# A change to a kernel

A Trainium2 kernel in raw Bass. Each change is traced through the code before it is run; then its result is given, and at the end why.

## The inputs

From the reference program:

~~~python
kernel_name = 'mk_adaln_ffn_d1_seqx_r8_3888e0'
~~~

The reference program's inputs, by name, type and shape:

~~~text
x: float32 [8, 128, 256]
cond_2048: float32 [8, 256]
L0_cond_Wq: float32 [128, 128]
L0_cond_Wk: float32 [128, 128]
L0_cond_Wv: float32 [128, 128]
L0_cond_b: float32 [1]
L0_ffn_w_gate: float32 [1024, 256]
L0_ffn_w_up: float32 [1024, 256]
L0_ffn_w_down: float32 [256, 1024]
L0_ffn_ln_weight: float32 [1024]
~~~

## The kernel

This version passes the check below. Parts that the changes do not touch are left out, as marked.

~~~python
import concourse.bass as bass
from concourse import mybir
from contextlib import ExitStack
B, C, T = 8, 128, 256
NH, DH = 16, 8
I = 1024
P = 128
NHP = NH // 2
QT = T // P
SLOTS = 7
SCALE = 1.0 / DH ** 0.5
NEG = 1.0e30
EPS = 1e-5
RMS_EPS = 1e-6
QMAX = 127.0
MAGIC = 12582912.0
NP_RING = 6
def adaln_ffn_kernel(nc, x, cond, wqT, wkT, wvT, att_b, wgT, wuT, wdT, ln_w, out):
    f32 = mybir.dt.float32
    bf16 = mybir.dt.bfloat16
    ALU = mybir.AluOpType
    ACT = mybir.ActivationFunctionType
    AX = mybir.AxisListType
    k_scr = nc.dram_tensor("k_scr", (B, SLOTS, 2, DH, NHP * T), bf16).ap()
    q_scr = nc.dram_tensor("q_scr", (B, SLOTS, 2, DH, NHP * T), bf16).ap()
    ctx = ExitStack()
    with ctx:
        def sb(name, shape, dt):
            return ctx.enter_context(nc.sbuf_tensor(name, shape, dt))
        def pb(name, shape, dt):
            return ctx.enter_context(nc.psum_tensor(name, shape, dt))
        def sem(name):
            return ctx.enter_context(nc.semaphore(name))
        x_sb = sb("x_sb", [P, B, T], f32)
        mask_bc = sb("mask_bc", [P, B, T], f32)
        mask8 = sb("mask8", [B, T], f32)
        b8 = sb("b8", [B, 1], f32)
        bias_t = sb("bias_t", [B, 4, T], f32)
        bias_parts = sb("bias_parts", [B, 3, T], bf16)
        ones8 = sb("ones8", [B, 1, T], bf16)
        zeros8 = sb("zeros8", [B, 1, T], bf16)
        wqk_sb = sb("wqk_sb", [P, 2, C], f32)
        wv_sb = sb("wv_sb", [P, C], f32)
        ident_f = sb("ident_f", [P, P], f32)
        ident_b = sb("ident_b", [P, P], bf16)
        ones_f = sb("ones_f", [P, P], f32)
        qk_f = sb("qk_f", [P, 2, T], f32)
        qk_r = sb("qk_r", [P, 2, T], f32)
        parts = sb("parts", [P, 2, 2, 3, T], bf16)
        k_st = [sb(f"k_st{r}", [P, NHP, T], bf16) for r in range(3)]
        q_bd = [sb(f"q_bd{r}", [P, 2, NHP, T], bf16) for r in range(3)]
        v_pad = [sb(f"v_pad{r}", [P, QT, NH, 32], f32) for r in range(3)]
# ... lines 53 to 66 left out
        w_f = sb("w_f", [P, 3, 2048], f32)
        w_q = sb("w_q", [P, 3, 2048], bf16)
        w_junk = sb("w_junk", [P, 2048], f32)
        w_abs = sb("w_abs", [P, 3], f32)
# ... lines 71 to 73 left out
        ln_bc = sb("ln_bc", [P, I], f32)
# ... lines 75 to 84 left out
        half_neg = sb("half_neg", [P, 1], f32)
# ... lines 86 to 101 left out
        y_ps = bank[2]
        misc = bank[3]
        misc_b = misc[:, :].bitcast(bf16)
        consts_in = sem("consts_in")
        x_in = [sem(f"x_in{r}") for r in range(2)]
        w_in = sem("w_in")
        mask_in = sem("mask_in")
        const_rows = sem("const_rows")
        scr_in = [sem(f"scr_in{r}") for r in range(2)]
        stack_in = [sem(f"stack_in{r}") for r in range(3)]
        nm_in = [sem(f"nm_in{r}") for r in range(2)]
        out_done = [sem(f"out_done{r}") for r in range(2)]
        zeroed = sem("zeroed")
        v_zeroed = sem("v_zeroed")
        ident_ready = sem("ident_ready")
        bias_step = sem("bias_step")
        small_const = sem("small_const")
        abs_done = sem("abs_done")
# ... lines 120 to 123 left out
        qk_copied = sem("qk_copied")
        k_masked = sem("k_masked")
        hi_ready = sem("hi_ready")
        parts_step = sem("parts_step")
# ... lines 128 to 164 left out
        LAG = 3
        FIRST, LAST = -4, B + 1
        def has(b):
            return 0 <= b < B
        block = ctx.enter_context(nc.Block())
        @block.sync
        def _(sp):
            sp.dma_start(x_sb[:, 0, :], x[0]).then_inc(x_in[0], 16)
            sp.dma_start(wqk_sb[:, 0, :], wqT).then_inc(consts_in, 16)
            sp.dma_start(wqk_sb[:, 1, :], wkT).then_inc(consts_in, 16)
            sp.dma_start(mask8[:, :], cond).then_inc(mask_in, 16)
            sp.dma_start(b8[:, :], att_b.partition_broadcast(B)).then_inc(mask_in, 16)
            sp.dma_start(x_sb[:, 1:B, :], x[1:B].rearrange("b c t -> c b t")).then_inc(x_in[1], 16)
            sp.dma_start(mask_bc[:, :, :].rearrange("p b t -> p (b t)"),
                         cond.rearrange("b t -> (b t)").partition_broadcast(P)).then_inc(consts_in, 16)
            sp.dma_start(wv_sb[:, :], wvT).then_inc(consts_in, 16)
            sp.wait_ge(small_const, 2)
            sp.wait_ge(bias_step, 8)
            for i in range(2):
                for part in range(3):
                    sp.dma_start(k_scr[:, SLOTS - 1, i, part].rearrange("b (h t) -> b h t", t=T),
                                 bias_parts[:, part:part + 1, :].to_broadcast([B, NHP, T])).then_inc(const_rows, 16)
                for scr, r0, r1, src in ((k_scr, 3, 6, ones8), (k_scr, 6, 8, zeros8),
                                         (q_scr, 0, 3, ones8), (q_scr, 3, 8, zeros8)):
                    sp.dma_start(scr[:, SLOTS - 1, i, r0:r1].rearrange("b r (h t) -> b (r h) t", t=T),
                                 src[:, :, :].to_broadcast([B, (r1 - r0) * NHP, T])).then_inc(const_rows, 16)
            def load_stacks(b):
                sp.wait_ge(scr_in[b % 2], 96 * (b // 2 + 1))
                if b == 0:
                    sp.wait_ge(const_rows, 14 * 16)
                    sp.wait_ge(zeroed, 6)
                if b >= 3:
                    sp.wait_ge(t_ready, 16 * (b - 2))
                for i in range(2):
                    sp.dma_start(q_bd[b % 3][64 * i:64 * i + 8 * SLOTS, i].rearrange("p h t -> p (h t)"),
                                 q_scr[b, :, i]).then_inc(stack_in[b % 3], 16)
                    sp.dma_start(k_st[b % 3][64 * i:64 * i + 8 * SLOTS].rearrange("p h t -> p (h t)"),
                                 k_scr[b, :, i]).then_inc(stack_in[b % 3], 16)
            def load_max_rows(b, tau):
                g = 2 * b + tau
                sp.wait_ge(nm_rows_ready, g + 1)
                for i in range(2):
                    sp.dma_start(q_bd[b % 3][64 * i + 51:64 * i + 54, i, 4 * tau:4 * tau + 4, :],
                                 nm_rows[12 * i:12 * i + 12, g % 2, :]).then_inc(nm_in[g % 2], 16)
            def store_parts(b):
                sp.wait_ge(parts_step, 3 * (b + 1))
                for scr, side in ((q_scr, 0), (k_scr, 1)):
                    src = parts[:, b % 2, side]
                    if side == 0:
                        lots = ((0, 3, src[:, 0:1, :].to_broadcast([P, 3, T])),
                                (3, 5, src[:, 1:2, :].to_broadcast([P, 2, T])), (5, 6, src[:, 2:3, :]))
                    else:
                        lots = ((0, 3, src[:, 0:3, :]), (3, 5, src[:, 0:2, :]), (5, 6, src[:, 0:1, :]))
                    for s0, s1, rows in lots:
                        sp.dma_start(scr[b, s0:s1].rearrange("s i d (h t) -> (i d h) s t", t=T), rows)\
                          .then_inc(scr_in[b % 2], 16)
            for n in range(FIRST, LAST + 1):
                if has(n):
                    load_max_rows(n, 1)
                if has(n + 2):
                    load_stacks(n + 2)
                if has(n + 3):
                    store_parts(n + 3)
                if has(n + 1):
                    load_max_rows(n + 1, 0)
            for b in range(B):
                sp.wait_ge(o_ready, b + 1)
                sp.dma_start(out[b], o_sb[:, b % 2, :]).then_inc(out_done[b % 2], 16)
            for r in range(2):
                sp.wait_ge(out_done[r], 16 * (B // 2))
        @block.gpsimd
        def _(pool):
            pool.memset(ones8[:, :, :], 1.0).then_inc(small_const, 1)
            pool.memset(zeros8[:, :, :], 0.0).then_inc(small_const, 1)
            for r in range(3):
                pool.memset(k_st[r][:, :, :].bitcast(f32), 0.0).then_inc(zeroed, 1)
            pool.memset(ones_f[:, :], 1.0).then_inc(small_const, 1)
            pool.memset(half_neg[:, :], -0.5).then_inc(small_const, 1)
            pool.memset(ident_f[:, :], 0.0).then_inc(ident_ready, 1)
            pool.memset(ident_b[:, :], 0.0).then_inc(ident_ready, 1)
            pool.wait_ge(ident_ready, 2)
            for m in (ident_f, ident_b):
                pool.affine_select(out=m[:, :], in_=m[:, :], compare_op=ALU.not_equal, fill=1.0,
                                   base=0, pattern=[[-1, P]], channel_multiplier=1).then_inc(ident_ready, 1)
            pool.dma_start(w_f[:, 0, :].rearrange("p (a n) -> p a n", a=2),
                           wgT.rearrange("(a p) n -> p a n", p=P)).then_inc(w_in, 16)
            pool.dma_start(w_f[:, 1, :].rearrange("p (a n) -> p a n", a=2),
                           wuT.rearrange("(a p) n -> p a n", p=P)).then_inc(w_in, 16)
            pool.dma_start(w_f[:, 2, :].rearrange("p (a n) -> p a n", a=8),
                           wdT.rearrange("(a p) n -> p a n", p=P)).then_inc(w_in, 16)
            pool.dma_start(ln_bc[:, :], ln_w.partition_broadcast(P)).then_inc(w_in, 16)
            for r in range(3):
                pool.memset(v_pad[r][:, :, :, :], 0.0).then_inc(v_zeroed, 1)
            def negate_maxes(b, tau):
                g = 2 * b + tau
                m = maxes[:, b % 2, tau, :].rearrange("p (a h) -> p a h", h=4)
                part = [nm_parts[:, :, :, k, :].rearrange("p q i h -> p (q i) h") for k in range(3)]
                r = [nm_t[:, k, :].rearrange("p (a h) -> p a h", h=4) for k in range(2)]
                pool.wait_ge(s_maxed, 8 * b + 4 * tau + 4)
                if g:
                    pool.wait_ge(nmT_ready, g)
                pool.tensor_scalar(part[0], m, -1.0, 1.0, ALU.mult, ALU.mult).then_inc(nm_step, 1)
                pool.wait_ge(nm_step, 5 * g + 1)
                pool.tensor_tensor(r[0], m, part[0], ALU.add).then_inc(nm_step, 1)
                pool.wait_ge(nm_step, 5 * g + 2)
                pool.tensor_scalar(part[1], r[0], -1.0, 1.0, ALU.mult, ALU.mult).then_inc(nm_step, 1)
                pool.wait_ge(nm_step, 5 * g + 3)
                pool.tensor_tensor(r[1], r[0], part[1], ALU.add).then_inc(nm_step, 1)
                pool.wait_ge(nm_step, 5 * g + 4)
                pool.tensor_scalar(part[2], r[1], -1.0, 1.0, ALU.mult, ALU.mult).then_inc(nm_step, 1)
            def round_y(b):
                pool.wait_ge(ym_ready, b + 1)
                if b:
                    pool.wait_ge(yqT_ready, b)
                pool.tensor_scalar(y_q[:, :], y_m[:, :], 1.0, -MAGIC, ALU.mult, ALU.add).then_inc(yq_ready, 1)
            def split_parts(b):
                lot = parts[:, b % 2]
                pool.wait_ge(hi_ready, b + 1)
                if b:
                    pool.wait_ge(parts_step, 3 * b)
                pool.tensor_tensor(qk_r[:, :, :], qk_f[:, :, :], lot[:, :, 0, :], ALU.subtract).then_inc(parts_step, 1)
                pool.wait_ge(parts_step, 3 * b + 1)
                pool.tensor_scalar(lot[:, :, 1, :], qk_r[:, :, :], 1.0, 1.0, ALU.mult, ALU.mult).then_inc(parts_step, 1)
                pool.wait_ge(parts_step, 3 * b + 2)
                pool.tensor_tensor(lot[:, :, 2, :], qk_r[:, :, :], lot[:, :, 1, :], ALU.subtract)\
                    .then_inc(parts_step, 1)
            def quantize_weights(step):
                m, k = divmod(step, 3)
                if k == 0:
                    pool.wait_ge(wscale_step, 3)
                    pool.wait_ge(abs_done, 3)
                    pool.tensor_scalar(w_f[:, m, :], w_f[:, m, :], w_mean[:, m:m + 1], w_neg[:, m:m + 1], ALU.min, ALU.max)\
                        .then_inc(wq_step, 1)
                elif k == 1:
                    pool.wait_ge(wq_step, step)
                    pool.tensor_scalar(w_f[:, m, :], w_f[:, m, :], w_inv[:, m:m + 1], MAGIC, ALU.mult, ALU.add).then_inc(wq_step, 1)
                else:
                    pool.wait_ge(wq_step, step)
                    pool.tensor_scalar(w_q[:, m, :], w_f[:, m, :], 1.0, -MAGIC, ALU.mult, ALU.add).then_inc(wq_step, 1)
            weight_steps = {1: (0,), 2: (1,), 3: (2,), 4: (3,), 5: (4, 5), 6: (6, 7), 7: (8,)}
            for n in range(FIRST, LAST + 1):
                if has(n):
                    negate_maxes(n, 1)
                if has(n - 2):
                    round_y(n - 2)
                if has(n + 3):
                    split_parts(n + 3)
                if has(n + 1):
                    negate_maxes(n + 1, 0)
                for step in weight_steps.get(n, ()):
                    quantize_weights(step)
                if has(n + 4):
                    b = n + 4
                    pool.wait_ge(qk_copied, b + 1)
                    if b == 0:
                        pool.wait_ge(consts_in, 64)
                    pool.tensor_tensor(qk_f[:, 1, :], qk_f[:, 1, :], mask_bc[:, b, :], ALU.mult).then_inc(k_masked, 1)
            pool.wait_ge(w_in, 64)
            def weight_hidden(u):
                b, f = divmod(u, 2)
                pool.wait_ge(hid_done, u + 1)
                if b >= 2:
                    pool.wait_ge(hm_done, b - 1)
                pool.tensor_tensor(hw[:, b % 2, 512 * f:512 * f + 512], hid[:, b % 2, f, :],
                                   ln_bc[:, 512 * f:512 * f + 512], ALU.mult).then_inc(hw_done, 1)
            def hidden_rms(b):
                c = slice(b, b + 1)
                pool.wait_ge(sq_done, b + 1)
                pool.tensor_scalar(h_ms[:, c], h_ssq[:, c], u_sq[:, c], RMS_EPS, ALU.mult, ALU.add).then_inc(hs_pool, 1)
                pool.wait_ge(hs_pool, 4 * b + 1)
                pool.tensor_tensor(h_rs[:, c], h_ms[:, c], half_neg[:, :], ALU.pow).then_inc(hs_pool, 1)
                pool.wait_ge(hs_pool, 4 * b + 2)
                pool.tensor_scalar(h_lim[:, c], h_ms[:, c], h_rs[:, c], u_eps[:, c], ALU.mult, ALU.mult)\
                    .then_inc(hs_pool, 1)
                pool.tensor_tensor(h_kr[:, c], h_rs[:, c], u_down[:, c], ALU.mult).then_inc(hs_pool, 1)
            pool.wait_ge(scales_ready, 5)
            for b in range(B + 1):
# ... lines 342 to 348 left out
        def _(act):
            def exponentials(t):
                act.wait_ge(t_ready, t + 1)
                if t >= NP_RING:
                    act.wait_ge(pv_done, (t - NP_RING) // 2 + 1)
                act.activation(probs[:, t % NP_RING].rearrange("p i t -> p (i t)"), t_ps[t % 2][:, :],
                               ACT.Exp, scale=SCALE).then_inc(exp_done, 1)
# ... lines 356 to 363 left out
            def place_values(b):
# ... lines 365 to 371 left out
                for s in range(2):
                    act.activation(dst[:, :, s, 9 * s:9 * s + DH], vv[:, :, s, :], ACT.Copy).then_inc(v_padded, 1)
                act.wait_ge(v_padded, 2 * b + 2)
                act.sem_inc(misc_free, 1)
            def copy_max_rows(b, tau):
                g = 2 * b + tau
                act.wait_ge(nmT_ready, g + 1)
                if g >= 2:
                    act.wait_ge(nm_in[g % 2], 32 * (g // 2))
                act.activation(nm_rows[:, g % 2, :], misc_b[0:24, 0:QT * P], ACT.Copy).then_inc(nm_rows_ready, 1)
                act.wait_ge(nm_rows_ready, g + 1)
                act.sem_inc(misc_free, 1)
            def copy_y_ints(b):
                act.wait_ge(yqT_ready, b + 1)
                act.activation(ffn_x[:, :, b, :], misc_b[:, 0:T].rearrange("p (a c) -> p a c", a=QT), ACT.Copy)\
                    .then_inc(ffn_x_ready, 1)
                act.wait_ge(ffn_x_ready, b + 1)
                act.sem_inc(misc_free, 1)
            def copy_qk(b):
                act.wait_ge(qk_ready, b + 1)
                if b:
                    act.wait_ge(parts_step, 3 * b - 2)
                act.activation(qk_f[:, :, :].rearrange("p a t -> p (a t)"), misc[:, :], ACT.Copy)\
                    .then_inc(qk_copied, 1)
                act.wait_ge(qk_copied, b + 1)
                act.sem_inc(misc_free, 1)
            def high_parts(b):
                act.wait_ge(k_masked, b + 1)
                if b >= 2:
                    act.wait_ge(scr_in[b % 2], 96 * (b // 2))
                act.activation(parts[:, b % 2, :, 0, :], qk_f[:, :, :], ACT.Copy).then_inc(hi_ready, 1)
            def sum_weights():
                act.wait_ge(w_in, 64)
                for m in range(3):
                    if m:
                        act.wait_ge(abs_done, m)
                    act.activation(w_junk[:, :], w_f[:, m, :], ACT.Abs, accum_out=w_abs[:, m:m + 1])\
                        .then_inc(abs_done, 1)
            for n in range(FIRST, LAST + 1):
                if n == 0:
                    sum_weights()
                for k in range(8):
                    pair = 8 * n + k - LAG
                    ongoing = 0 <= pair < 8 * B
# ... lines 416 to 434 left out
                        copy_max_rows(n + 1, 0)
                    if ongoing:
                        exponentials(2 * pair + 1)
                    if k == 1 and has(n + 3):
                        high_parts(n + 3)
            def silu_unit(u):
                b, f = divmod(u, 2)
                act.wait_ge(gu_ready, u + 1)
                if u >= 2:
                    act.wait_ge(hid_done, u - 1)
                act.activation(silu_g[:, f, :], s_ps[:, f, 0].rearrange("p a t -> p (a t)"), ACT.Silu,
                               scale=g_scale[:, b:b + 1]).then_inc(silu_done, 1)
            def square_hidden(b):
                act.wait_ge(hid_done, 2 * b + 2)
                if b:
                    act.wait_ge(sq_done, b)
                act.activation(hid_sq[:, :], hid[:, b % 2].rearrange("p f n -> p (f n)"), ACT.Square,
                               accum_out=h_ssq[:, b:b + 1]).then_inc(sq_done, 1)
            def round_hidden(b):
                act.wait_ge(hm_done, b + 1)
                if b >= 2:
                    act.wait_ge(hT_ready, b - 1)
                act.activation(h_q[:, b % 2, :], h_m[:, b % 2, :], ACT.Copy, bias=-MAGIC).then_inc(hq_done, 1)
            def copy_hidden_t(b):
                act.wait_ge(hT_ready, b + 1)
                if b >= 2:
                    act.wait_ge(down_ready, b - 1)
                act.activation(h_T[:, b % 2].rearrange("p a t -> p (a t)"), t_ps[b % 2][:, :].bitcast(bf16), ACT.Copy)\
                    .then_inc(hT_copied, 1)
# ... lines 464 to 474 left out
                    copy_hidden_t(b - 3)
        @block.vector
        def _(dve):
            for r in range(3):
                dve.memset(q_bd[r][:, :, :, :].rearrange("p i h t -> p (i h t)").bitcast(f32), 0.0)\
                   .then_inc(zeroed, 1)
            dve.wait_ge(mask_in, 32)
            dve.tensor_scalar(bias_t[:, 0, :], mask8[:, :], 1.0, NEG, ALU.subtract, ALU.mult).then_inc(bias_step, 1)
            dve.wait_ge(bias_step, 1)
            dve.scalar_tensor_tensor(out=bias_t[:, 1, :], in0=mask8[:, :], scalar=b8[:, 0:1], in1=bias_t[:, 0, :],
                                     op0=ALU.mult, op1=ALU.add).then_inc(bias_step, 1)
            dve.wait_ge(bias_step, 2)
            dve.tensor_scalar(bias_t[:, 0, :], bias_t[:, 1, :], 1.0 / SCALE, None, ALU.mult).then_inc(bias_step, 1)
            dve.wait_ge(bias_step, 3)
            dve.tensor_copy(bias_parts[:, 0, :], bias_t[:, 0, :]).then_inc(bias_step, 1)
            dve.wait_ge(bias_step, 4)
            dve.tensor_tensor(bias_t[:, 2, :], bias_t[:, 0, :], bias_parts[:, 0, :], ALU.subtract).then_inc(bias_step, 1)
            dve.wait_ge(bias_step, 5)
            dve.tensor_copy(bias_parts[:, 1, :], bias_t[:, 2, :]).then_inc(bias_step, 1)
            dve.wait_ge(bias_step, 6)
            dve.tensor_tensor(bias_t[:, 3, :], bias_t[:, 2, :], bias_parts[:, 1, :], ALU.subtract).then_inc(bias_step, 1)
            dve.wait_ge(bias_step, 7)
            dve.tensor_copy(bias_parts[:, 2, :], bias_t[:, 3, :]).then_inc(bias_step, 1)
            dve.wait_ge(v_zeroed, 3)
            for r in range(3):
                ones_at = v_pad[r][:, :, :, :].rearrange("p k (a s) n -> p (k a) s n", s=2)
                for s in range(2):
                    dve.memset(ones_at[:, :, s, 9 * s + DH:9 * s + DH + 1], 1.0).then_inc(small_const, 1)
            def mean_weights():
                dve.wait_ge(wsum_ready, 1)
                dve.tensor_scalar(w_mean[:, :], misc[:, 0:3], 1.0 / (I * T), EPS, ALU.mult, ALU.max)\
                   .then_inc(wscale_step, 1)
                dve.wait_ge(wscale_step, 1)
                dve.sem_inc(misc_free, 1)
                dve.reciprocal(w_inv[:, :], w_mean[:, :]).then_inc(wscale_step, 1)
                dve.tensor_scalar(w_neg[:, :], w_mean[:, :], -1.0, None, ALU.mult).then_inc(wscale_step, 1)
            for n in range(FIRST, LAST + 1):
                for k in range(8):
                    if n == 0 and k == 6:
                        mean_weights()
                    if k == 6 and has(n - 1):
                        b = n - 1
# ... lines 517 to 520 left out
                        for s in range(2):
                            dve.reciprocal(y_rec[:, :, :, s], y4[:, :, :, 9 * s + DH]).then_inc(yn_step, 1)
                        dve.wait_ge(yn_step, 4 * b + 2)
                        yo = y_n[:, :, :].rearrange("p q (t j s d) -> p (q t) j s d", j=4, s=2, d=DH)
                        for s in range(2):
                            dve.tensor_tensor(yo[:, :, :, s, :], y4[:, :, :, 9 * s:9 * s + DH],
                                              y_rec[:, :, :, s:s + 1].to_broadcast([P, 4, 4, DH]),
                                              ALU.mult).then_inc(yn_step, 1)
                        dve.wait_ge(yn_step, 4 * b + 4)
                        dve.sem_inc(misc_free, 1)
                    if k == 0 and has(n - 2):
# ... lines 532 to 536 left out
                        dve.tensor_scalar(y_step[:, b:b + 1], y_amax[:, b:b + 1], EPS, 1.0 / QMAX,
                                          ALU.max, ALU.mult).then_inc(yq_scale, 1)
                        dve.wait_ge(yq_scale, 3 * b + 2)
                        dve.reciprocal(y_qs[:, b:b + 1], y_step[:, b:b + 1]).then_inc(yq_scale, 1)
# ... lines 541 to 567 left out
            def hidden_maximum(b):
                dve.wait_ge(hw_done, 2 * b + 2)
                dve.tensor_reduce(h_amax[:, b:b + 1], hw[:, b % 2, :], AX.X, ALU.max, apply_absolute_value=True)\
                   .then_inc(amax_done, 1)
# ... lines 572 to 590 left out
            def add_residual(b):
# ... lines 592 to 595 left out
                dve.scalar_tensor_tensor(out=o_sb[:, b % 2, :], in0=bank[2 + b % 2][:, 0:T], scalar=h_os[:, b:b + 1],
                                         in1=x_sb[:, b, :], op0=ALU.mult, op1=ALU.add).then_inc(o_ready, 1)
            for b in range(B + 4):
                if b < B:
# ... lines 600 to 613 left out
        def _(pe):
            held = [0]
            def take_misc():
                if held[0]:
                    pe.wait_ge(misc_free, held[0])
                held[0] += 1
            def add_weight_sums():
                take_misc()
                pe.wait_ge(small_const, 4)
                pe.wait_ge(abs_done, 3)
                pe.matmul(misc[:, 0:3], ones_f[:, :], w_abs[:, :], start=True, stop=True).then_inc(wsum_ready, 1)
            def project_qk(b):
                take_misc()
                pe.wait_ge(x_in[min(b, 1)], 16)
                if b == 0:
                    pe.wait_ge(consts_in, 64)
                for side in range(2):
                    last = pe.matmul(misc[:, side * T:side * T + T], wqk_sb[:, side, :], x_sb[:, b, :],
                                     start=True, stop=True)
                last.then_inc(qk_ready, 1)
            def project_v(b):
                take_misc()
                for kt in range(QT):
                    last = pe.matmul(misc[:, kt * C:kt * C + C], x_sb[:, b, kt * P:kt * P + P], wv_sb[:, :],
                                     start=True, stop=True)
                last.then_inc(v_ready, 1)
# ... lines 640 to 654 left out
            def scores_t(pair, e):
# ... lines 656 to 664 left out
                pe.matmul(t_ps[t % 2][:, :].rearrange("p (i t) -> p i t", i=2), k_st[b % 3][:, hp, kt * P:kt * P + P],
                          q_bd[b % 3][:, :, hp, :], start=True, stop=True).then_inc(t_ready, 1)
            def values(pair):
                b, w = divmod(pair, 8)
                v, kt = divmod(w, 2)
                tau, s = divmod(v, 2)
                pe.wait_ge(exp_done, 2 * pair + 2)
                if w == 0:
                    pe.wait_ge(v_padded, 2 * b + 2)
                    pe.wait_ge(small_const, 10)
                    if b:
                        pe.wait_ge(y_raw_ready, b)
                for e in range(2):
# ... lines 678 to 684 left out
            def transpose_maxes(b, tau):
                g = 2 * b + tau
                take_misc()
                pe.wait_ge(ident_ready, 4)
                pe.wait_ge(nm_step, 5 * g + 5)
                for qt in range(QT):
                    last = pe.transpose(misc_b[0:24, qt * P:qt * P + P],
                                        nm_parts[:, qt].rearrange("p i k h -> p (i k h)"), ident_b[:, :])
                last.then_inc(nmT_ready, 1)
            def y_to_positions(b):
                take_misc()
                pe.wait_ge(y_raw_ready, b + 1)
                for qt in range(QT):
                    for tau in range(2):
                        a = 2 * qt + tau
                        last = pe.transpose(misc[:, a * P:a * P + P], y_raw[:, tau, qt * P:qt * P + P], ident_f[:, :])
                last.then_inc(yT_ready, 1)
            def y_to_channels(b):
                take_misc()
                pe.wait_ge(yn_step, 4 * b + 4)
                for qt in range(QT):
                    last = pe.transpose(misc[:, qt * P:qt * P + P], y_n[:, qt, :], ident_f[:, :])
                last.then_inc(ync_ready, 1)
            def y_ints_to_positions(b):
                take_misc()
                pe.wait_ge(yq_ready, b + 1)
                for tt in range(QT):
                    last = pe.transpose(misc_b[:, tt * P:tt * P + P], y_q[:, tt * P:tt * P + P], ident_b[:, :])
                last.then_inc(yqT_ready, 1)
            for n in range(FIRST, LAST + 1):
                for k in range(8):
# ... lines 716 to 730 left out
                        project_v(n + 1)
                    if k == 6 and has(n - 1):
                        y_to_positions(n - 1)
                    if k == 6 and n == 0:
                        add_weight_sums()
                    if k == 7 and has(n + 1):
                        transpose_maxes(n + 1, 0)
# ... lines 738 to 743 left out
            def gate_and_up(u):
                b, f = divmod(u, 2)
                if u == 0:
                    pe.wait_ge(wq_step, 9)
                    pe.wait_ge(ffn_x_ready, B)
                    pe.wait_ge(s_maxed, 8 * B)
                if u >= 2:
                    pe.wait_ge(hid_done, u - 1)
                for m in range(2):
                    for a in range(QT):
                        last = pe.matmul(s_ps[:, f, m].rearrange("p a t -> p (a t)"), ffn_x[:, a, b, :],
                                         w_q[:, m, a * I + 512 * f:a * I + 512 * f + 512],
                                         start=(a == 0), stop=(a == QT - 1))
                last.then_inc(gu_ready, 1)
            def transpose_hidden(b):
                pe.wait_ge(hq_done, b + 1)
                if b >= 2:
                    pe.wait_ge(hT_copied, b - 1)
                dst = t_ps[b % 2][:, :].bitcast(bf16)
                for c in range(8):
                    last = pe.transpose(dst[:, c * P:c * P + P], h_q[:, b % 2, c * P:c * P + P], ident_b[:, :])
                last.then_inc(hT_ready, 1)
# ... lines 766 to 779 left out
                    gate_and_up(2 * b + 1)
                if has(b - 2):
                    transpose_hidden(b - 2)
_INS = ["x", "cond", "wqT", "wkT", "wvT", "att_b", "wgT", "wuT", "wdT", "ln_w"]
def kernel(x, cond_2048, L0_cond_Wq, L0_cond_Wk, L0_cond_Wv, L0_cond_b, L0_ffn_w_gate, L0_ffn_w_up,
           L0_ffn_w_down, L0_ffn_ln_weight):
    import numpy as np
    import concourse.bacc as bacc
    from concourse.bass_utils import run_bass_kernel_spmd as run
    def by_row_order(w):
        w = np.asarray(w).reshape(2, 2, 2, 2, DH, C)
        return np.ascontiguousarray(w.transpose(5, 1, 4, 0, 3, 2).reshape(C, C))
    def t(w):
        return np.ascontiguousarray(np.asarray(w).T)
    given = [np.ascontiguousarray(x), np.ascontiguousarray(cond_2048), by_row_order(L0_cond_Wq),
             by_row_order(L0_cond_Wk), t(L0_cond_Wv), np.ascontiguousarray(L0_cond_b), t(L0_ffn_w_gate),
             t(L0_ffn_w_up), t(L0_ffn_w_down), np.ascontiguousarray(L0_ffn_ln_weight)]
    nc = bacc.Bacc("TRN2", target_bir_lowering=False, num_devices=1)
    arrays, args = {}, []
    for name, a in zip(_INS, given):
        arrays["in_" + name] = a
        args.append(nc.dram_tensor("in_" + name, a.shape, mybir.dt.from_np(a.dtype), kind="ExternalInput").ap())
    out = nc.dram_tensor("out_0", (B, C, T), mybir.dt.float32, kind="ExternalOutput").ap()
    adaln_ffn_kernel(nc, *args, out)
    return run(nc, [arrays], core_ids=[0]).results[0]["out_0"]
~~~

## The check

Each version is built for the chip and then run in the instruction-level simulator with its race detector on. The run must end, and the outputs must be finite and agree with the reference within bounds. A version can fail by a data race, a semaphore race, a deadlock, NaN or inf, wrong values, a read of memory that it has not written, or a refusal by the build. The simulator fills memory that was never written with NaN and refuses most reads of bytes that still belong to an earlier tile.

## Change 1, to the kernel above

~~~diff
--- before.py
+++ after.py
@@ -15,7 +15,7 @@
 QMAX = 127.0
 MAGIC = 12582912.0
 NP_RING = 6
-def adaln_ffn_kernel(nc, x, cond, wqT, wkT, wvT, att_b, wgT, wuT, wdT, ln_w, out):
+def adaln_ffn_kernel(nc, x, cond, wqkT, wvT, att_b, wgT, wuT, wdT, ln_w, out):
     f32 = mybir.dt.float32
     bf16 = mybir.dt.bfloat16
     ALU = mybir.AluOpType
@@ -102,16 +102,23 @@
         y_ps = bank[2]
         misc = bank[3]
         misc_b = misc[:, :].bitcast(bf16)
-        consts_in = sem("consts_in")
-        x_in = [sem(f"x_in{r}") for r in range(2)]
-        w_in = sem("w_in")
+        wqk_in = sem("wqk_in")
+        wv_in = sem("wv_in")
+        x_in = [sem(f"x_in{r}") for r in range(3)]
+        mask_bc_in = [sem(f"mask_bc_in{r}") for r in range(3)]
+        w_in = [sem(f"w_in{m}") for m in range(3)]
+        ln_in = sem("ln_in")
         mask_in = sem("mask_in")
+        rows_cleared = sem("rows_cleared")
         const_rows = sem("const_rows")
+        bias_rows_done = sem("bias_rows_done")
         scr_in = [sem(f"scr_in{r}") for r in range(2)]
         stack_in = [sem(f"stack_in{r}") for r in range(3)]
         nm_in = [sem(f"nm_in{r}") for r in range(2)]
         out_done = [sem(f"out_done{r}") for r in range(2)]
-        zeroed = sem("zeroed")
+        q_zeroed = sem("q_zeroed")
+        k_zeroed = sem("k_zeroed")
+        ones_at_side = sem("ones_at_side")
         v_zeroed = sem("v_zeroed")
         ident_ready = sem("ident_ready")
         bias_step = sem("bias_step")
@@ -166,33 +173,35 @@
         FIRST, LAST = -4, B + 1
         def has(b):
             return 0 <= b < B
+        def store_bias(queue, i, done):
+            queue.wait_ge(bias_step, 9)
+            for part in range(3):
+                queue.dma_start(k_scr[:, SLOTS - 1, i, part].rearrange("b (h t) -> b h t", t=T),
+                                bias_parts[:, part:part + 1, :].to_broadcast([B, NHP, T])).then_inc(done, 16)
         block = ctx.enter_context(nc.Block())
         @block.sync
         def _(sp):
-            sp.dma_start(x_sb[:, 0, :], x[0]).then_inc(x_in[0], 16)
-            sp.dma_start(wqk_sb[:, 0, :], wqT).then_inc(consts_in, 16)
-            sp.dma_start(wqk_sb[:, 1, :], wkT).then_inc(consts_in, 16)
+            def load_inputs(r, b0, b1):
+                sp.dma_start(x_sb[:, b0:b1, :], x[b0:b1].rearrange("b c t -> c b t")).then_inc(x_in[r], 16)
+                sp.dma_start(mask_bc[:, b0:b1, :].rearrange("p b t -> p (b t)"),
+                             cond[b0:b1].rearrange("b t -> (b t)").partition_broadcast(P)).then_inc(mask_bc_in[r], 16)
             sp.dma_start(mask8[:, :], cond).then_inc(mask_in, 16)
             sp.dma_start(b8[:, :], att_b.partition_broadcast(B)).then_inc(mask_in, 16)
-            sp.dma_start(x_sb[:, 1:B, :], x[1:B].rearrange("b c t -> c b t")).then_inc(x_in[1], 16)
-            sp.dma_start(mask_bc[:, :, :].rearrange("p b t -> p (b t)"),
-                         cond.rearrange("b t -> (b t)").partition_broadcast(P)).then_inc(consts_in, 16)
-            sp.dma_start(wv_sb[:, :], wvT).then_inc(consts_in, 16)
-            sp.wait_ge(small_const, 2)
-            sp.wait_ge(bias_step, 8)
+            sp.dma_start(x_sb[:, 0, :], x[0]).then_inc(x_in[0], 16)
+            sp.dma_start(wqk_sb[:, :, :].rearrange("p a c -> p (a c)"), wqkT).then_inc(wqk_in, 16)
+            sp.dma_start(mask_bc[:, 0, :], cond[0].partition_broadcast(P)).then_inc(mask_bc_in[0], 16)
+            sp.wait_ge(rows_cleared, 32)
             for i in range(2):
-                for part in range(3):
-                    sp.dma_start(k_scr[:, SLOTS - 1, i, part].rearrange("b (h t) -> b h t", t=T),
-                                 bias_parts[:, part:part + 1, :].to_broadcast([B, NHP, T])).then_inc(const_rows, 16)
-                for scr, r0, r1, src in ((k_scr, 3, 6, ones8), (k_scr, 6, 8, zeros8),
-                                         (q_scr, 0, 3, ones8), (q_scr, 3, 8, zeros8)):
-                    sp.dma_start(scr[:, SLOTS - 1, i, r0:r1].rearrange("b r (h t) -> b (r h) t", t=T),
-                                 src[:, :, :].to_broadcast([B, (r1 - r0) * NHP, T])).then_inc(const_rows, 16)
+                sp.dma_start(q_scr[:, SLOTS - 1, i, 0:3].rearrange("b r (h t) -> b (r h) t", t=T),
+                             ones8[:, :, :].to_broadcast([B, 3 * NHP, T])).then_inc(const_rows, 16)
             def load_stacks(b):
                 sp.wait_ge(scr_in[b % 2], 96 * (b // 2 + 1))
                 if b == 0:
-                    sp.wait_ge(const_rows, 14 * 16)
-                    sp.wait_ge(zeroed, 6)
+                    sp.wait_ge(const_rows, 5 * 16)
+                    sp.wait_ge(bias_rows_done, 3 * 16)
+                if b < 3:
+                    sp.wait_ge(q_zeroed, b + 1)
+                    sp.wait_ge(k_zeroed, b + 1)
                 if b >= 3:
                     sp.wait_ge(t_ready, 16 * (b - 2))
                 for i in range(2):
@@ -207,24 +216,37 @@
                     sp.dma_start(q_bd[b % 3][64 * i + 51:64 * i + 54, i, 4 * tau:4 * tau + 4, :],
                                  nm_rows[12 * i:12 * i + 12, g % 2, :]).then_inc(nm_in[g % 2], 16)
             def store_parts(b):
-                sp.wait_ge(parts_step, 3 * (b + 1))
-                for scr, side in ((q_scr, 0), (k_scr, 1)):
-                    src = parts[:, b % 2, side]
-                    if side == 0:
-                        lots = ((0, 3, src[:, 0:1, :].to_broadcast([P, 3, T])),
-                                (3, 5, src[:, 1:2, :].to_broadcast([P, 2, T])), (5, 6, src[:, 2:3, :]))
+                q, k = parts[:, b % 2, 0], parts[:, b % 2, 1]
+                for ready, stage in ((hi_ready, b + 1), (parts_step, 3 * b + 2), (parts_step, 3 * b + 3)):
+                    if b == 0 and stage == 2:
+                        store_bias(sp, 0, const_rows)
+                    sp.wait_ge(ready, stage)
+                    if ready is hi_ready:
+                        lots = ((q_scr, 0, 3, q[:, 0:1, :].to_broadcast([P, 3, T])), (k_scr, 5, 6, k[:, 0:1, :]))
+                    elif stage == 3 * b + 2:
+                        lots = ((q_scr, 3, 5, q[:, 1:2, :].to_broadcast([P, 2, T])), (k_scr, 3, 5, k[:, 0:2, :]))
                     else:
-                        lots = ((0, 3, src[:, 0:3, :]), (3, 5, src[:, 0:2, :]), (5, 6, src[:, 0:1, :]))
-                    for s0, s1, rows in lots:
+                        lots = ((q_scr, 5, 6, q[:, 2:3, :]), (k_scr, 0, 3, k[:, 0:3, :]))
+                    for scr, s0, s1, rows in lots:
                         sp.dma_start(scr[b, s0:s1].rearrange("s i d (h t) -> (i d h) s t", t=T), rows)\
                           .then_inc(scr_in[b % 2], 16)
             for n in range(FIRST, LAST + 1):
                 if has(n):
                     load_max_rows(n, 1)
+                if 0 <= n < 3:
+                    sp.dma_start(w_f[:, n, :].rearrange("p (a n) -> p a n", a=(2, 2, 8)[n]),
+                                 (wgT, wuT, wdT)[n].rearrange("(a p) n -> p a n", p=P)).then_inc(w_in[n], 16)
+                if n == 3:
+                    sp.dma_start(ln_bc[:, :], ln_w.partition_broadcast(P)).then_inc(ln_in, 16)
                 if has(n + 2):
                     load_stacks(n + 2)
+                if n == -2:
+                    load_inputs(2, 3, B)
+                    sp.dma_start(wv_sb[:, :], wvT).then_inc(wv_in, 16)
                 if has(n + 3):
                     store_parts(n + 3)
+                if n == -3:
+                    load_inputs(1, 1, 3)
                 if has(n + 1):
                     load_max_rows(n + 1, 0)
             for b in range(B):
@@ -236,25 +258,43 @@
         def _(pool):
             pool.memset(ones8[:, :, :], 1.0).then_inc(small_const, 1)
             pool.memset(zeros8[:, :, :], 0.0).then_inc(small_const, 1)
-            for r in range(3):
-                pool.memset(k_st[r][:, :, :].bitcast(f32), 0.0).then_inc(zeroed, 1)
-            pool.memset(ones_f[:, :], 1.0).then_inc(small_const, 1)
-            pool.memset(half_neg[:, :], -0.5).then_inc(small_const, 1)
+            pool.wait_ge(small_const, 2)
+            for scr, src in ((q_scr, zeros8), (k_scr, ones8)):
+                pool.dma_start(scr[:, SLOTS - 1].rearrange("b i r (h t) -> b (i r h) t", t=T),
+                               src[:, :, :].to_broadcast([B, 2 * DH * NHP, T])).then_inc(rows_cleared, 16)
+            pool.memset(k_st[0][:, :, :].bitcast(f32), 0.0).then_inc(k_zeroed, 1)
+            pool.wait_ge(mask_in, 32)
+            pool.tensor_scalar(bias_t[:, 0, :], mask8[:, :], -1.0, NEG, ALU.add, ALU.mult).then_inc(bias_step, 1)
+            pool.tensor_scalar(bias_t[:, 1, :], mask8[:, :], b8[:, 0:1], 1.0, ALU.mult, ALU.mult).then_inc(bias_step, 1)
+            pool.wait_ge(bias_step, 2)
+            pool.tensor_tensor(bias_t[:, 2, :], bias_t[:, 0, :], bias_t[:, 1, :], ALU.add).then_inc(bias_step, 1)
+            pool.wait_ge(bias_step, 3)
+            pool.tensor_scalar(bias_t[:, 0, :], bias_t[:, 2, :], 1.0 / SCALE, 1.0, ALU.mult, ALU.mult)                .then_inc(bias_step, 1)
+            pool.wait_ge(bias_step, 4)
+            pool.tensor_scalar(bias_parts[:, 0, :], bias_t[:, 0, :], 1.0, 1.0, ALU.mult, ALU.mult)                .then_inc(bias_step, 1)
+            pool.wait_ge(bias_step, 5)
+            pool.tensor_tensor(bias_t[:, 1, :], bias_t[:, 0, :], bias_parts[:, 0, :], ALU.subtract)                .then_inc(bias_step, 1)
+            pool.wait_ge(bias_step, 6)
+            pool.tensor_scalar(bias_parts[:, 1, :], bias_t[:, 1, :], 1.0, 1.0, ALU.mult, ALU.mult)                .then_inc(bias_step, 1)
+            pool.wait_ge(bias_step, 7)
+            pool.tensor_tensor(bias_t[:, 3, :], bias_t[:, 1, :], bias_parts[:, 1, :], ALU.subtract)                .then_inc(bias_step, 1)
+            pool.wait_ge(bias_step, 8)
+            pool.tensor_scalar(bias_parts[:, 2, :], bias_t[:, 3, :], 1.0, 1.0, ALU.mult, ALU.mult)                .then_inc(bias_step, 1)
+            pool.wait_ge(rows_cleared, 32)
+            store_bias(pool, 1, bias_rows_done)
+            pool.memset(ident_b[:, :], 0.0).then_inc(ident_ready, 1)
             pool.memset(ident_f[:, :], 0.0).then_inc(ident_ready, 1)
-            pool.memset(ident_b[:, :], 0.0).then_inc(ident_ready, 1)
             pool.wait_ge(ident_ready, 2)
-            for m in (ident_f, ident_b):
+            for m in (ident_b, ident_f):
                 pool.affine_select(out=m[:, :], in_=m[:, :], compare_op=ALU.not_equal, fill=1.0,
                                    base=0, pattern=[[-1, P]], channel_multiplier=1).then_inc(ident_ready, 1)
-            pool.dma_start(w_f[:, 0, :].rearrange("p (a n) -> p a n", a=2),
-                           wgT.rearrange("(a p) n -> p a n", p=P)).then_inc(w_in, 16)
-            pool.dma_start(w_f[:, 1, :].rearrange("p (a n) -> p a n", a=2),
-                           wuT.rearrange("(a p) n -> p a n", p=P)).then_inc(w_in, 16)
-            pool.dma_start(w_f[:, 2, :].rearrange("p (a n) -> p a n", a=8),
-                           wdT.rearrange("(a p) n -> p a n", p=P)).then_inc(w_in, 16)
-            pool.dma_start(ln_bc[:, :], ln_w.partition_broadcast(P)).then_inc(w_in, 16)
-            for r in range(3):
+            pool.memset(v_pad[0][:, :, :, :], 0.0).then_inc(v_zeroed, 1)
+            def prepare_rings(r):
+                pool.memset(k_st[r][:, :, :].bitcast(f32), 0.0).then_inc(k_zeroed, 1)
                 pool.memset(v_pad[r][:, :, :, :], 0.0).then_inc(v_zeroed, 1)
+                if r == 2:
+                    pool.memset(ones_f[:, :], 1.0).then_inc(small_const, 1)
+                    pool.memset(half_neg[:, :], -0.5).then_inc(small_const, 1)
             def negate_maxes(b, tau):
                 g = 2 * b + tau
                 m = maxes[:, b % 2, tau, :].rearrange("p (a h) -> p a h", h=4)
@@ -301,25 +341,27 @@
                 else:
                     pool.wait_ge(wq_step, step)
                     pool.tensor_scalar(w_q[:, m, :], w_f[:, m, :], 1.0, -MAGIC, ALU.mult, ALU.add).then_inc(wq_step, 1)
-            weight_steps = {1: (0,), 2: (1,), 3: (2,), 4: (3,), 5: (4, 5), 6: (6, 7), 7: (8,)}
+            weight_steps = {4: (0, 1), 5: (2, 3), 6: (4, 5), 7: (6, 7), 8: (8,)}
             for n in range(FIRST, LAST + 1):
                 if has(n):
                     negate_maxes(n, 1)
                 if has(n - 2):
                     round_y(n - 2)
-                if has(n + 3):
+                if has(n + 3) and n + 3:
                     split_parts(n + 3)
+                    if n + 3 < 3:
+                        prepare_rings(n + 3)
                 if has(n + 1):
                     negate_maxes(n + 1, 0)
                 for step in weight_steps.get(n, ()):
                     quantize_weights(step)
-                if has(n + 4):
+                if has(n + 4) and n + 4:
                     b = n + 4
                     pool.wait_ge(qk_copied, b + 1)
-                    if b == 0:
-                        pool.wait_ge(consts_in, 64)
+                    if b in (1, 3):
+                        pool.wait_ge(mask_bc_in[(b + 1) // 2], 16)
                     pool.tensor_tensor(qk_f[:, 1, :], qk_f[:, 1, :], mask_bc[:, b, :], ALU.mult).then_inc(k_masked, 1)
-            pool.wait_ge(w_in, 64)
+            pool.wait_ge(ln_in, 16)
             def weight_hidden(u):
                 b, f = divmod(u, 2)
                 pool.wait_ge(hid_done, u + 1)
@@ -400,16 +442,12 @@
                 if b >= 2:
                     act.wait_ge(scr_in[b % 2], 96 * (b // 2))
                 act.activation(parts[:, b % 2, :, 0, :], qk_f[:, :, :], ACT.Copy).then_inc(hi_ready, 1)
-            def sum_weights():
-                act.wait_ge(w_in, 64)
-                for m in range(3):
-                    if m:
-                        act.wait_ge(abs_done, m)
-                    act.activation(w_junk[:, :], w_f[:, m, :], ACT.Abs, accum_out=w_abs[:, m:m + 1])\
-                        .then_inc(abs_done, 1)
+            def sum_weights(m):
+                act.wait_ge(w_in[m], 16)
+                if m:
+                    act.wait_ge(abs_done, m)
+                act.activation(w_junk[:, :], w_f[:, m, :], ACT.Abs, accum_out=w_abs[:, m:m + 1]).then_inc(abs_done, 1)
             for n in range(FIRST, LAST + 1):
-                if n == 0:
-                    sum_weights()
                 for k in range(8):
                     pair = 8 * n + k - LAG
                     ongoing = 0 <= pair < 8 * B
@@ -435,8 +473,10 @@
                         copy_max_rows(n + 1, 0)
                     if ongoing:
                         exponentials(2 * pair + 1)
-                    if k == 1 and has(n + 3):
+                    if k == 1 and has(n + 3) and n + 3:
                         high_parts(n + 3)
+                    if k == 3 and 0 <= n - 1 < 3:
+                        sum_weights(n - 1)
             def silu_unit(u):
                 b, f = divmod(u, 2)
                 act.wait_ge(gu_ready, u + 1)
@@ -475,31 +515,28 @@
                     copy_hidden_t(b - 3)
         @block.vector
         def _(dve):
-            for r in range(3):
+            dve.memset(q_bd[0][:, :, :, :].rearrange("p i h t -> p (i h t)").bitcast(f32), 0.0).then_inc(q_zeroed, 1)
+            lot = parts[:, 0]
+            dve.wait_ge(qk_copied, 1)
+            dve.wait_ge(mask_bc_in[0], 16)
+            dve.tensor_tensor(qk_f[:, 1, :], qk_f[:, 1, :], mask_bc[:, 0, :], ALU.mult).then_inc(k_masked, 1)
+            dve.wait_ge(k_masked, 1)
+            dve.tensor_copy(lot[:, :, 0, :], qk_f[:, :, :]).then_inc(hi_ready, 1)
+            dve.wait_ge(hi_ready, 1)
+            dve.tensor_tensor(qk_r[:, :, :], qk_f[:, :, :], lot[:, :, 0, :], ALU.subtract).then_inc(parts_step, 1)
+            dve.wait_ge(parts_step, 1)
+            dve.tensor_copy(lot[:, :, 1, :], qk_r[:, :, :]).then_inc(parts_step, 1)
+            dve.wait_ge(parts_step, 2)
+            dve.tensor_tensor(lot[:, :, 2, :], qk_r[:, :, :], lot[:, :, 1, :], ALU.subtract).then_inc(parts_step, 1)
+            for r in range(1, 3):
                 dve.memset(q_bd[r][:, :, :, :].rearrange("p i h t -> p (i h t)").bitcast(f32), 0.0)\
-                   .then_inc(zeroed, 1)
-            dve.wait_ge(mask_in, 32)
-            dve.tensor_scalar(bias_t[:, 0, :], mask8[:, :], 1.0, NEG, ALU.subtract, ALU.mult).then_inc(bias_step, 1)
-            dve.wait_ge(bias_step, 1)
-            dve.scalar_tensor_tensor(out=bias_t[:, 1, :], in0=mask8[:, :], scalar=b8[:, 0:1], in1=bias_t[:, 0, :],
-                                     op0=ALU.mult, op1=ALU.add).then_inc(bias_step, 1)
-            dve.wait_ge(bias_step, 2)
-            dve.tensor_scalar(bias_t[:, 0, :], bias_t[:, 1, :], 1.0 / SCALE, None, ALU.mult).then_inc(bias_step, 1)
-            dve.wait_ge(bias_step, 3)
-            dve.tensor_copy(bias_parts[:, 0, :], bias_t[:, 0, :]).then_inc(bias_step, 1)
-            dve.wait_ge(bias_step, 4)
-            dve.tensor_tensor(bias_t[:, 2, :], bias_t[:, 0, :], bias_parts[:, 0, :], ALU.subtract).then_inc(bias_step, 1)
-            dve.wait_ge(bias_step, 5)
-            dve.tensor_copy(bias_parts[:, 1, :], bias_t[:, 2, :]).then_inc(bias_step, 1)
-            dve.wait_ge(bias_step, 6)
-            dve.tensor_tensor(bias_t[:, 3, :], bias_t[:, 2, :], bias_parts[:, 1, :], ALU.subtract).then_inc(bias_step, 1)
-            dve.wait_ge(bias_step, 7)
-            dve.tensor_copy(bias_parts[:, 2, :], bias_t[:, 3, :]).then_inc(bias_step, 1)
-            dve.wait_ge(v_zeroed, 3)
-            for r in range(3):
-                ones_at = v_pad[r][:, :, :, :].rearrange("p k (a s) n -> p (k a) s n", s=2)
-                for s in range(2):
-                    dve.memset(ones_at[:, :, s, 9 * s + DH:9 * s + DH + 1], 1.0).then_inc(small_const, 1)
+                   .then_inc(q_zeroed, 1)
+            def ones_beside_values():
+                dve.wait_ge(v_zeroed, 3)
+                for r in range(3):
+                    ones_at = v_pad[r][:, :, :, :].rearrange("p k (a s) n -> p (k a) s n", s=2)
+                    for s in range(2):
+                        dve.memset(ones_at[:, :, s, 9 * s + DH:9 * s + DH + 1], 1.0).then_inc(ones_at_side, 1)
             def mean_weights():
                 dve.wait_ge(wsum_ready, 1)
                 dve.tensor_scalar(w_mean[:, :], misc[:, 0:3], 1.0 / (I * T), EPS, ALU.mult, ALU.max)\
@@ -510,7 +547,9 @@
                 dve.tensor_scalar(w_neg[:, :], w_mean[:, :], -1.0, None, ALU.mult).then_inc(wscale_step, 1)
             for n in range(FIRST, LAST + 1):
                 for k in range(8):
-                    if n == 0 and k == 6:
+                    if n == 0 and k == 1:
+                        ones_beside_values()
+                    if n == 4 and k == 3:
                         mean_weights()
                     if k == 6 and has(n - 1):
                         b = n - 1
@@ -624,15 +663,17 @@
                 pe.matmul(misc[:, 0:3], ones_f[:, :], w_abs[:, :], start=True, stop=True).then_inc(wsum_ready, 1)
             def project_qk(b):
                 take_misc()
-                pe.wait_ge(x_in[min(b, 1)], 16)
+                pe.wait_ge(x_in[(b + 1) // 2 if b < 3 else 2], 16)
                 if b == 0:
-                    pe.wait_ge(consts_in, 64)
+                    pe.wait_ge(wqk_in, 16)
                 for side in range(2):
                     last = pe.matmul(misc[:, side * T:side * T + T], wqk_sb[:, side, :], x_sb[:, b, :],
                                      start=True, stop=True)
                 last.then_inc(qk_ready, 1)
             def project_v(b):
                 take_misc()
+                if b == 0:
+                    pe.wait_ge(wv_in, 16)
                 for kt in range(QT):
                     last = pe.matmul(misc[:, kt * C:kt * C + C], x_sb[:, b, kt * P:kt * P + P], wv_sb[:, :],
                                      start=True, stop=True)
@@ -671,7 +712,8 @@
                 pe.wait_ge(exp_done, 2 * pair + 2)
                 if w == 0:
                     pe.wait_ge(v_padded, 2 * b + 2)
-                    pe.wait_ge(small_const, 10)
+                    if b < 3:
+                        pe.wait_ge(ones_at_side, 6)
                     if b:
                         pe.wait_ge(y_raw_ready, b)
                 for e in range(2):
@@ -731,7 +773,7 @@
                         project_v(n + 1)
                     if k == 6 and has(n - 1):
                         y_to_positions(n - 1)
-                    if k == 6 and n == 0:
+                    if k == 3 and n == 4:
                         add_weight_sums()
                     if k == 7 and has(n + 1):
                         transpose_maxes(n + 1, 0)
@@ -780,7 +822,7 @@
                     gate_and_up(2 * b + 1)
                 if has(b - 2):
                     transpose_hidden(b - 2)
-_INS = ["x", "cond", "wqT", "wkT", "wvT", "att_b", "wgT", "wuT", "wdT", "ln_w"]
+_INS = ["x", "cond", "wqkT", "wvT", "att_b", "wgT", "wuT", "wdT", "ln_w"]
 def kernel(x, cond_2048, L0_cond_Wq, L0_cond_Wk, L0_cond_Wv, L0_cond_b, L0_ffn_w_gate, L0_ffn_w_up,
            L0_ffn_w_down, L0_ffn_ln_weight):
     import numpy as np
@@ -791,8 +833,8 @@
         return np.ascontiguousarray(w.transpose(5, 1, 4, 0, 3, 2).reshape(C, C))
     def t(w):
         return np.ascontiguousarray(np.asarray(w).T)
-    given = [np.ascontiguousarray(x), np.ascontiguousarray(cond_2048), by_row_order(L0_cond_Wq),
-             by_row_order(L0_cond_Wk), t(L0_cond_Wv), np.ascontiguousarray(L0_cond_b), t(L0_ffn_w_gate),
+    wqkT = np.concatenate([by_row_order(L0_cond_Wq), by_row_order(L0_cond_Wk)], axis=1)
+    given = [np.ascontiguousarray(x), np.ascontiguousarray(cond_2048), wqkT, t(L0_cond_Wv), np.ascontiguousarray(L0_cond_b), t(L0_ffn_w_gate),
              t(L0_ffn_w_up), t(L0_ffn_w_down), np.ascontiguousarray(L0_ffn_ln_weight)]
     nc = bacc.Bacc("TRN2", target_bir_lowering=False, num_devices=1)
     arrays, args = {}, []
~~~

### Trace

1. Diff hunks in order.
 - Signature, `_INS`, `kernel`: `wqT` and `wkT` become one `wqkT` of shape (128, 256).
 - Semaphores: `consts_in` and `zeroed` go. `wqk_in`, `wv_in`, `x_in[3]`, `mask_bc_in[3]`, `w_in[3]`, `ln_in`, `rows_cleared`, `bias_rows_done`, `q_zeroed`, `k_zeroed` and `ones_at_side` come.
 - SP: inputs are loaded in pieces, the constant scratch rows are split, `store_parts` has three stages, and the weight loads move here.
 - Pool: clears slot 6, computes the bias, stores half of it, `prepare_rings(r)`, item 0 skipped, new `weight_steps`.
 - ACT: `sum_weights(m)` at n = m + 1, k = 3; `high_parts(0)` skipped.
 - DVE: item 0's masking and split before the loop, `ones_beside_values`, `mean_weights` at n = 4.
 - PE: new waits in `project_qk`, `project_v` and `values`; `add_weight_sums` at n = 4, k = 3.

2. Weights. `np.concatenate([... Wq, ... Wk], axis=1)` puts Q in columns 0–127 and K in 128–255. `wqk_sb` viewed as `p (a c)` has the same order, so side 0 is Q. One DMA raises `wqk_in` to 16, and `project_qk(0)` waits for 16.

3. Input pieces. `x_in[(b + 1) // 2 if b < 3 else 2]` gives 0, 1, 1, 2, 2… for b = 0, 1, 2, 3, 4…; the loads cover [0], [1,3) and [3,8). Pool waits for `mask_bc_in` 1 at b = 1 and 2 at b = 3; b = 2 and b ≥ 4 follow on the same engine. DVE waits for piece 0. Does SP issue piece 1 too late? It comes after `store_parts(0)`, which needs only item 0 and the bias. Piece 2 and `wv` follow `load_stacks(0)`, which needs item 0's stores and the constants. `project_qk(3)` and `project_v(0)` belong to PE's n = -1, and neither feeds those SP waits. No cycle.

4. Scratch slot 6. Pool writes zeros to every row of `q_scr` slot 6 and ones to every row of `k_scr` slot 6, after `small_const` 2. `(i r h)` is 2·8·8 = 128 runs of T, matching `to_broadcast([B, 2 * DH * NHP, T])`. Are the later writes ordered? SP waits for `rows_cleared` 32, the full total of two DMAs, before the Q ones in rows 0–2; Pool waits for the same before its bias rows. The Trainium skill's DMA page says only the full count means the data has landed, and 32 is the full count here. K rows 6–7 are now ones where zeros stood. Q rows 6–7 stay zero, so their products remain zero. Q rows 3–5 receive the maxima as before.

5. Counts into `load_stacks(0)`. `const_rows`: two ones DMAs plus three bias DMAs is 5, and the wait is 5·16. `bias_rows_done`: three, wait 48. `store_bias(sp, 0, ...)` runs where b == 0 and stage == 2; for b = 0 the stages are 1, 2, 3, so exactly once.

6. Bias on Pool. Increments: two first ops (2), sum (3), scale (4), part 0 (5), residual (6), part 1 (7), residual (8), part 2 (9). Each wait asks for everything issued before it. `bias_t[:, 0]` is rewritten after its reader at count 3, and `bias_t[:, 1]` likewise at count 6. The values equal `(mask - 1) * NEG + mask * b`, divided by SCALE. `b8` and `mask8` are covered by `mask_in` 32. All operands are SBUF, legal on Pool, and each tensor-scalar call supplies both scalars.

7. Item 0 on DVE. PE's first misc use is unblocked, so ACT raises `qk_copied` to 1. DVE masks (`k_masked` 1), copies the high part (`hi_ready` 1), subtracts (`parts_step` 1), copies (2) and subtracts (3), with a wait before every dependent op. Could `copy_qk(1)` overwrite `qk_f` early? It waits for `parts_step` 3·1 − 2 = 1, raised by the last reader of `qk_f`. Could Pool's increments mix with DVE's? `split_parts(1)` waits for `parts_step` 3; Pool's `k_masked` 2 follows `qk_copied` 2, itself behind `parts_step` 1; ACT's `hi_ready` 2 follows `k_masked` 2. Single order throughout, and `qk_r` is free at `parts_step` 3.

8. `store_parts`. Stage one sends Q slots 0–2 and K slot 5 from the high part; stage two Q 3–4 from the middle and K 3–4 from high and middle; stage three Q 5 and K 0–2. These match the old lots. The waits 3b + 2 and 3b + 3 cover the parts read. Six DMAs give 96 per item. For b = 2, ACT waits for `scr_in[0]` 96 before writing parity 0, so no store of item 2 counts into item 0's total. Middle trip b = 4: 192, consistent.

9. Rings. `k_zeroed` and `q_zeroed` rise in order r = 0, 1, 2, and `load_stacks(b)` waits for b + 1. `prepare_rings(1)` runs at Pool n = -2 behind `hi_ready` 2; ACT reaches that without stack 1. `prepare_rings(2)` at n = -1 precedes `negate_maxes(0, 0)`, so no score stands in front of it. Part of `place_values` is left out, so its own wait on the clearing cannot be read; `v_pad[0]` is cleared before Pool's loop, and the third clear depends on `high_parts(2)` at ACT n = -1, k = 1.

10. Ones columns. DVE waits for `v_zeroed` 3 and writes columns 8 and 17; values go to 0–7 and 9–16. Six increments, and `values` waits for 6 for b < 3. Later items inherit this on PE. `small_const` now totals 4 (ones8, zeros8, `ones_f`, `half_neg`), which `add_weight_sums` waits for.

11. Weights. SP loads m at n = 0, 1, 2, after `load_max_rows(n, 1)`; ACT reads m at n = m + 1, k = 3, a trip later. `abs_done` reaches 3 at ACT n = 3, before PE's n = 4 sum. Does the misc turn block? PE's next taker waits for DVE's `mean_weights`, placed at the start of k = 3, before that step's later work; DVE's earlier steps rest on PE work already issued as far as printed lines show. Parts of these loops are left out.

12. Pool's `weight_steps` lists 0–8 in order over n = 4…8, within LAST = 9. `wscale_step` 3 comes from DVE n = 4. Step 4 waits for `wq_step` 4, all earlier steps. The final 9 meets `gate_and_up`. `ln_bc` is loaded at SP n = 3, read after `ln_in` 16.

13. Identities. Order swapped, but both memsets precede the selects through `ident_ready` 2, and PE waits for 4. No new buffers, and about a dozen more semaphores.

14. Weighing. No fault follows from the printed lines. The riskiest access is `copy_qk(1)` overwriting `qk_f` while DVE splits item 0, closed by `act.wait_ge(parts_step, 3 * b - 2)`. The remaining doubt is a cycle through the left-out ordering of the misc turns or of `place_values`. The forecast is a pass.

Verdict before the run: it passes the check (chance of passing: 82 in 100).

### Result

The version passed the check.

## Why change 1 passed

A near version failed with a data race:

~~~text
RaceCondition: Single-core race (core 0)
WRITE(k_scr) without proper synchronization with prior op WRITE(k_scr) that updates rows_cleared to 32, but this WRITE only waited on rows_cleared >= 0. Both are SDMA packets (numbered per (queue, engine) ring, over the whole run, in the order their producers registered them): prior is packets on SWDGE queue 0 (qPoolDynamic) engines 8,9,10,11,12,13,14,15 (#1 on engine 0); current is packets on SWDGE queue 0 (qPoolDynamic) engines 0,1,2,3,4,5,6,7 (#2 on engine 0): the two DMAs spray these bytes over their engines differently (or the simulator does not know which engine moves which byte of one o [cut]
[cut]
~~~

From that version to this one:

~~~diff
--- before.py
+++ after.py
@@ -281,4 +281,5 @@
             pool.wait_ge(bias_step, 8)
             pool.tensor_scalar(bias_parts[:, 2, :], bias_t[:, 3, :], 1.0, 1.0, ALU.mult, ALU.mult)                .then_inc(bias_step, 1)
+            pool.wait_ge(rows_cleared, 32)
             store_bias(pool, 1, bias_rows_done)
             pool.memset(ident_b[:, :], 0.0).then_inc(ident_ready, 1)
~~~

The change writes scratch slot 6 twice. Pool's two `rows_cleared` DMAs fill every row of `q_scr` and `k_scr` slot 6, and later DMAs overwrite part of those rows with ones or bias. Slot 6 comes out right only if each overwrite starts after the clearing has landed. SP has `sp.wait_ge(rows_cleared, 32)`; Pool has `pool.wait_ge(rows_cleared, 32)` directly before `store_bias(pool, 1, bias_rows_done)`.

The near version lacks only that Pool line. Its message names the pair: a write of `k_scr` against the prior write of `k_scr` that brings `rows_cleared` to 32, with the later one having "only waited on rows_cleared >= 0". Both are packets on SWDGE queue 0, on different engines. The nine bias steps between them on Pool wait for `mask_in` or `bias_step`, which say nothing about the completion of the clearing DMAs.

The rule comes from the Trainium skill's DMA page and agrees with the message: two DMA writes from one queue are not ordered, across engines nothing orders them, and only the full semaphore count shows that data has landed. Two DMAs at 16 each make 32. On a chip without the wait, the clearing's ones could land over bias rows; not run there.

The trace in hindsight. The forecast was right. Step 4 decided it: it asked whether the later writes are ordered, quoted the full count of 32 and named Pool's wait as well as SP's. Step 14 put the greatest risk elsewhere, at `copy_qk(1)` overwriting `qk_f`; that wait does hold, but the near version broke at step 4's place. Steps 9 and 11 rested partly on left-out lines, in `place_values` and the order of the misc turns; the pass settles for the simulator that no cycle arises there.

To carry over. When a change clears a whole DRAM region by DMA and then overwrites part of it, check that every issuing engine is ordered after the clearing's full semaphore count first, for example by a wait of its own or behind an engine that waited, the engine that issued the clearing included.
